# Router PSUM buffering and its hand-off in the pipelined mixture-of-experts phase of a GPS graph layer

A Trainium2 kernel in raw Bass, reviewed for correctness before it was run.

## The reference

~~~python
import numpy as np
import jax
import jax.numpy as jnp
def _softmax(x, axis=-1):
    return jax.nn.softmax(x, axis=axis)
def _gelu(x):
    return jax.nn.gelu(x, approximate=True)
def _silu(x):
    return jax.nn.silu(x)
def _sigmoid(x):
    return jax.nn.sigmoid(x)
def _layernorm(x, axis=-1, eps=1e-05):
    m = jnp.mean(x, axis=axis, keepdims=True)
    v = jnp.var(x, axis=axis, keepdims=True)
    return (x - m) / jnp.sqrt(v + eps)
def _scatter_add(tgt, idx, src, axis=0):
    return tgt.at[idx].add(src)
def _segment_sum(src, seg, n):
    return jax.ops.segment_sum(src, seg, n)
kernel_name = 'mk_gps_d1_gnn_r8_8de486'
def setup_inputs(seed: int=0):
    np.random.seed(seed)
    _w = jnp.asarray
    def _rec_inputs():
        import jax
        import jax.numpy as jnp
        _gk = jax.random.key(seed)
        x = -0.0002117 + 1 * jax.random.normal(jax.random.fold_in(_gk, 1), (6250, 512), jnp.float32)
        src = jax.random.randint(jax.random.fold_in(_gk, 2), (100000,), 0, 6250, jnp.int32)
        dst = jax.random.randint(jax.random.fold_in(_gk, 3), (100000,), 0, 6250, jnp.int32)
        _o = jnp.argsort(dst, stable=True)
        src = src[_o]
        dst = dst[_o]
        return (x, src, dst)
    x, src, dst = _rec_inputs()
    def _L0_gnn_setup():
        import jax, jax.numpy as jnp
        import numpy as np
        N_NODES = 6250
        DIM = 512
        N_EDGES = 20000
        key = jax.random.key(seed)
        k_x, k_e, k_ws, k_bs, k_wn, k_bn = jax.random.split(key, 6)
        scale = 1.0 / np.sqrt(DIM)
        return {'x': jax.random.normal(k_x, (N_NODES, DIM), dtype=jnp.float32), 'edge_index': jax.random.randint(k_e, (2, N_EDGES), 0, N_NODES, dtype=jnp.int64), 'self_w': jax.random.uniform(k_ws, (DIM, DIM), jnp.float32, -scale, scale), 'self_b': jax.random.uniform(k_bs, (DIM,), jnp.float32, -scale, scale), 'neigh_w': jax.random.uniform(k_wn, (DIM, DIM), jnp.float32, -scale, scale), 'neigh_b': jax.random.uniform(k_bn, (DIM,), jnp.float32, -scale, scale)}
    _L0_gnn_all = _L0_gnn_setup()
    _L0_gnn_in = {k: v for k, v in _L0_gnn_all.items() if k in ('self_w', 'self_b', 'neigh_w', 'neigh_b')}
    del _L0_gnn_all
    def _L0_mix_setup():
        import jax, jax.numpy as jnp
        import numpy as np
        EPS = 1e-06
        H = 8
        DH = 64
        LN_EPS = 1e-05
        def _layernorm(x, g, b):
            m = jnp.mean(x, axis=-1, keepdims=True)
            v = jnp.mean(jnp.square(x - m), axis=-1, keepdims=True)
            return (x - m) / jnp.sqrt(v + LN_EPS) * g + b
        def _flow_attention(x, Wq, bq, Wk, bk, Wv, bv, Wo, bo):
            B, L, D = x.shape
            S = L
            q = jax.nn.sigmoid((x @ Wq + bq).reshape(B, L, H, DH).transpose(0, 2, 1, 3))
            k = jax.nn.sigmoid((x @ Wk + bk).reshape(B, S, H, DH).transpose(0, 2, 1, 3))
            v = (x @ Wv + bv).reshape(B, S, H, DH).transpose(0, 2, 1, 3)
            sink_incoming = 1.0 / jnp.einsum('nhld,nhd->nhl', q + EPS, k.sum(axis=2) + EPS)
            source_outgoing = 1.0 / jnp.einsum('nhld,nhd->nhl', k + EPS, q.sum(axis=2) + EPS)
            conserved_sink = jnp.einsum('nhld,nhd->nhl', q + EPS, (k * source_outgoing[..., None]).sum(axis=2) + EPS)
            conserved_source = jnp.einsum('nhld,nhd->nhl', k + EPS, (q * sink_incoming[..., None]).sum(axis=2) + EPS)
            conserved_source = jnp.clip(conserved_source, -1.0, 1.0)
            sink_allocation = jax.nn.sigmoid(conserved_sink * (float(L) / float(S)))
            source_competition = jax.nn.softmax(conserved_source, axis=-1) * float(S)
            kv = jnp.einsum('nhld,nhlm->nhdm', k, v * source_competition[..., None])
            o = jnp.einsum('nhld,nhdm->nhlm', q * sink_incoming[..., None], kv)
            o = o * sink_allocation[..., None]
            o = o.transpose(0, 2, 1, 3).reshape(B, L, D)
            return o @ Wo + bo
        key = jax.random.key(seed)
        ks = jax.random.split(key, 16)
        B, L, D, F = (2, 2048, 512, 256)
        s = 0.02
        inp = {'x': jax.random.normal(ks[0], (B, L, D), dtype=jnp.float32), 'Wq': jax.random.normal(ks[1], (D, D), dtype=jnp.float32) * s, 'bq': jnp.zeros((D,), jnp.float32), 'Wk': jax.random.normal(ks[2], (D, D), dtype=jnp.float32) * s, 'bk': jnp.zeros((D,), jnp.float32), 'Wv': jax.random.normal(ks[3], (D, D), dtype=jnp.float32) * s, 'bv': jnp.zeros((D,), jnp.float32), 'Wo': jax.random.normal(ks[4], (D, D), dtype=jnp.float32) * s, 'bo': jnp.zeros((D,), jnp.float32), 'W1': jax.random.normal(ks[5], (D, F), dtype=jnp.float32) * s, 'b1': jnp.zeros((F,), jnp.float32), 'W2': jax.random.normal(ks[6], (F, D), dtype=jnp.float32) * s, 'b2': jnp.zeros((D,), jnp.float32), 'g1': jnp.ones((D,), jnp.float32), 'be1': jnp.zeros((D,), jnp.float32), 'g2': jnp.ones((D,), jnp.float32), 'be2': jnp.zeros((D,), jnp.float32)}
        return inp
    _L0_mix_all = _L0_mix_setup()
    _L0_mix_in = {k: v for k, v in _L0_mix_all.items() if k in ('Wq', 'bq', 'Wk', 'bk', 'Wv', 'bv', 'Wo', 'bo', 'W1', 'b1', 'W2', 'b2', 'g1', 'be1', 'g2', 'be2')}
    del _L0_mix_all
    def _L0_ffn_setup():
        import jax, jax.numpy as jnp
        import numpy as np
        B, T, D, F, E, K = (8, 1024, 512, 256, 8, 2)
        def _moe_forward(x, Wr, br, W1, b1, W2, b2):
            Bx, Tx, Dx = x.shape
            xf = x.reshape(-1, Dx)
            logits = xf @ Wr + br
            probs = jax.nn.softmax(logits, axis=-1)
            vals, idx = jax.lax.top_k(probs, K)
            cw = (jax.nn.one_hot(idx, E, dtype=x.dtype) * vals[..., None]).sum(axis=1)
            def body(acc, params):
                W1e, b1e, W2e, b2e, cwe = params
                h = jax.nn.relu(xf @ W1e + b1e)
                y = h @ W2e + b2e
                return (acc + cwe[:, None] * y, None)
            out, _ = jax.lax.scan(body, jnp.zeros_like(xf), (W1, b1, W2, b2, cw.T))
            return out.reshape(Bx, Tx, Dx)
        key = jax.random.key(seed)
        k0, k1, k2, k3 = jax.random.split(key, 4)
        s_d = 1.0 / np.sqrt(D)
        s_f = 1.0 / np.sqrt(F)
        return {'x': jax.random.normal(k0, (B, T, D), jnp.float32), 'Wr': jax.random.uniform(k1, (D, E), jnp.float32, -s_d, s_d), 'br': jnp.zeros((E,), jnp.float32), 'W1': jax.random.uniform(k2, (E, D, F), jnp.float32, -s_d, s_d), 'b1': jnp.zeros((E, F), jnp.float32), 'W2': jax.random.uniform(k3, (E, F, D), jnp.float32, -s_f, s_f), 'b2': jnp.zeros((E, D), jnp.float32)}
    _L0_ffn_all = _L0_ffn_setup()
    _L0_ffn_in = {k: v for k, v in _L0_ffn_all.items() if k in ('Wr', 'br', 'W1', 'b1', 'W2', 'b2')}
    del _L0_ffn_all
    return {'x': x, 'src': src, 'dst': dst, 'L0_gnn_self_w': _L0_gnn_in['self_w'], 'L0_gnn_self_b': _L0_gnn_in['self_b'], 'L0_gnn_neigh_w': _L0_gnn_in['neigh_w'], 'L0_gnn_neigh_b': _L0_gnn_in['neigh_b'], 'L0_mix_Wq': _L0_mix_in['Wq'], 'L0_mix_bq': _L0_mix_in['bq'], 'L0_mix_Wk': _L0_mix_in['Wk'], 'L0_mix_bk': _L0_mix_in['bk'], 'L0_mix_Wv': _L0_mix_in['Wv'], 'L0_mix_bv': _L0_mix_in['bv'], 'L0_mix_Wo': _L0_mix_in['Wo'], 'L0_mix_bo': _L0_mix_in['bo'], 'L0_mix_W1': _L0_mix_in['W1'], 'L0_mix_b1': _L0_mix_in['b1'], 'L0_mix_W2': _L0_mix_in['W2'], 'L0_mix_b2': _L0_mix_in['b2'], 'L0_mix_g1': _L0_mix_in['g1'], 'L0_mix_be1': _L0_mix_in['be1'], 'L0_mix_g2': _L0_mix_in['g2'], 'L0_mix_be2': _L0_mix_in['be2'], 'L0_ffn_Wr': _L0_ffn_in['Wr'], 'L0_ffn_br': _L0_ffn_in['br'], 'L0_ffn_W1': _L0_ffn_in['W1'], 'L0_ffn_b1': _L0_ffn_in['b1'], 'L0_ffn_W2': _L0_ffn_in['W2'], 'L0_ffn_b2': _L0_ffn_in['b2']}
def reference(x, src, dst, L0_gnn_self_w, L0_gnn_self_b, L0_gnn_neigh_w, L0_gnn_neigh_b, L0_mix_Wq, L0_mix_bq, L0_mix_Wk, L0_mix_bk, L0_mix_Wv, L0_mix_bv, L0_mix_Wo, L0_mix_bo, L0_mix_W1, L0_mix_b1, L0_mix_W2, L0_mix_b2, L0_mix_g1, L0_mix_be1, L0_mix_g2, L0_mix_be2, L0_ffn_Wr, L0_ffn_br, L0_ffn_W1, L0_ffn_b1, L0_ffn_W2, L0_ffn_b2):
    import jax
    import jax.numpy as jnp
    def _L0_gnn_ref(x, edge_index, self_w, self_b, neigh_w, neigh_b):
        import jax, jax.numpy as jnp
        import numpy as np
        N_NODES = 6250
        DIM = 512
        N_EDGES = 20000
        row, col = (edge_index[0], edge_index[1])
        agg = jax.ops.segment_sum(x[col], row, num_segments=x.shape[0])
        out = jnp.dot(x, self_w.T) + self_b + jnp.dot(agg, neigh_w.T) + neigh_b
        return jax.nn.relu(out)
    def _L0_mix_ref(x, Wq, bq, Wk, bk, Wv, bv, Wo, bo, W1, b1, W2, b2, g1, be1, g2, be2):
        import jax, jax.numpy as jnp
        import numpy as np
        EPS = 1e-06
        H = 8
        DH = 64
        LN_EPS = 1e-05
        def _layernorm(x, g, b):
            m = jnp.mean(x, axis=-1, keepdims=True)
            v = jnp.mean(jnp.square(x - m), axis=-1, keepdims=True)
            return (x - m) / jnp.sqrt(v + LN_EPS) * g + b
        def _flow_attention(x, Wq, bq, Wk, bk, Wv, bv, Wo, bo):
            B, L, D = x.shape
            S = L
            q = jax.nn.sigmoid((x @ Wq + bq).reshape(B, L, H, DH).transpose(0, 2, 1, 3))
            k = jax.nn.sigmoid((x @ Wk + bk).reshape(B, S, H, DH).transpose(0, 2, 1, 3))
            v = (x @ Wv + bv).reshape(B, S, H, DH).transpose(0, 2, 1, 3)
            sink_incoming = 1.0 / jnp.einsum('nhld,nhd->nhl', q + EPS, k.sum(axis=2) + EPS)
            source_outgoing = 1.0 / jnp.einsum('nhld,nhd->nhl', k + EPS, q.sum(axis=2) + EPS)
            conserved_sink = jnp.einsum('nhld,nhd->nhl', q + EPS, (k * source_outgoing[..., None]).sum(axis=2) + EPS)
            conserved_source = jnp.einsum('nhld,nhd->nhl', k + EPS, (q * sink_incoming[..., None]).sum(axis=2) + EPS)
            conserved_source = jnp.clip(conserved_source, -1.0, 1.0)
            sink_allocation = jax.nn.sigmoid(conserved_sink * (float(L) / float(S)))
            source_competition = jax.nn.softmax(conserved_source, axis=-1) * float(S)
            kv = jnp.einsum('nhld,nhlm->nhdm', k, v * source_competition[..., None])
            o = jnp.einsum('nhld,nhdm->nhlm', q * sink_incoming[..., None], kv)
            o = o * sink_allocation[..., None]
            o = o.transpose(0, 2, 1, 3).reshape(B, L, D)
            return o @ Wo + bo
        sa = _flow_attention(_layernorm(x, g1, be1), Wq, bq, Wk, bk, Wv, bv, Wo, bo)[0]
        x = x + sa
        h = _layernorm(x, g2, be2)
        h = jax.nn.gelu(h @ W1 + b1, approximate=False) @ W2 + b2
        return x + h
    def _L0_ffn_ref(x, Wr, br, W1, b1, W2, b2):
        import jax, jax.numpy as jnp
        import numpy as np
        B, T, D, F, E, K = (8, 1024, 512, 256, 8, 2)
        def _moe_forward(x, Wr, br, W1, b1, W2, b2):
            Bx, Tx, Dx = x.shape
            xf = x.reshape(-1, Dx)
            logits = xf @ Wr + br
            probs = jax.nn.softmax(logits, axis=-1)
            vals, idx = jax.lax.top_k(probs, K)
            cw = (jax.nn.one_hot(idx, E, dtype=x.dtype) * vals[..., None]).sum(axis=1)
            def body(acc, params):
                W1e, b1e, W2e, b2e, cwe = params
                h = jax.nn.relu(xf @ W1e + b1e)
                y = h @ W2e + b2e
                return (acc + cwe[:, None] * y, None)
            out, _ = jax.lax.scan(body, jnp.zeros_like(xf), (W1, b1, W2, b2, cw.T))
            return out.reshape(Bx, Tx, Dx)
        return _moe_forward(x, Wr, br, W1, b1, W2, b2)
    edge_index = jnp.stack([src, dst])
    xn = _layernorm(x, axis=-1)
    x = x + _L0_gnn_ref(xn, edge_index, L0_gnn_self_w, L0_gnn_self_b, L0_gnn_neigh_w, L0_gnn_neigh_b) + _L0_mix_ref(xn[None], L0_mix_Wq, L0_mix_bq, L0_mix_Wk, L0_mix_bk, L0_mix_Wv, L0_mix_bv, L0_mix_Wo, L0_mix_bo, L0_mix_W1, L0_mix_b1, L0_mix_W2, L0_mix_b2, L0_mix_g1, L0_mix_be1, L0_mix_g2, L0_mix_be2)[0]
    x = x + _L0_ffn_ref(_layernorm(x, axis=-1)[None], L0_ffn_Wr, L0_ffn_br, L0_ffn_W1, L0_ffn_b1, L0_ffn_W2, L0_ffn_b2)[0]
    return x
_drawn_inputs = setup_inputs
def setup_inputs(seed=0):
    import zlib
    import numpy as np
    out = dict(_drawn_inputs(seed))
    spreads = {'L0_mix_bq': (0.0, 2.0),
     'L0_mix_bk': (0.0, 2.0),
     'L0_mix_bv': (0.0, 0.605),
     'L0_mix_bo': (0.0, 0.361),
     'L0_mix_b1': (0.0, 0.8),
     'L0_mix_b2': (0.0, 0.372),
     'L0_mix_g1': (1.0, 0.6),
     'L0_mix_be1': (0.0, 0.8),
     'L0_mix_g2': (1.0, 0.6),
     'L0_mix_be2': (0.0, 2.0),
     'L0_ffn_br': (0.0, 0.533),
     'L0_ffn_b1': (0.0, 2.0),
     'L0_ffn_b2': (0.0, 0.636)}
    factors = {'L0_gnn_self_b': 8.0,
     'L0_gnn_neigh_b': 7.76,
     'L0_mix_Wq': 8.0,
     'L0_mix_Wk': 8.0,
     'L0_mix_Wv': 8.0,
     'L0_mix_Wo': 3.988,
     'L0_ffn_W1': 3.16}
    for name, (base, spread) in spreads.items():
        noise = np.random.default_rng([zlib.crc32(name.encode()), seed]).standard_normal(out[name].shape)
        drawn = base * np.exp(spread * noise) if base else spread * noise
        out[name] = jnp.asarray(drawn.astype(out[name].dtype))
    for name, factor in factors.items():
        out[name] = (out[name] * factor).astype(out[name].dtype)
    return out
~~~

## The kernel before

This version deadlocked:

~~~text
DeadlockException: Deadlock detected!
simulate(): machine quiescent with 31 timeline(s) still parked — deadlock:
  core 0 I-4123: parked on SemWait { wait: SyncWait { sync_type: semaphore, id: 146, ant_name: Some("f_mv5"), wait_mode: sem_ge_reg, wait_value: None, wait_reg: Some("Pool_tmp_4120") }, receive_overhead_ns: 35 }
  core 0 I-4181: parked on DeviceAcquire { device: Engine { engine: PE, component: WAIT_STAGE }, role: OTHER, parts: DeviceParts { mask: 65535, mode: 0 } }
  core 0 I-4181: parked on SemWait { wait: SyncWait { sync_type: semaphore, id: 156, ant_name: Some("f_cc"), wait_mode: sem_ge_reg, wait_value: None, wait_reg: Some("PE_tmp_4172") }, receive_overhead_ns: 29 }
  core 0 I-4182: parked on DeviceAcquire { device: Engine { engine: PE, component: WAIT_STAGE }, role: OTHER, parts: DeviceParts { mask: 65535, mode: 0 } }
  core 0 I-4183: parked on DeviceAcquire { device: Engine { engine: PE, component: WAIT_STAGE }, role: OTHER, parts: DeviceParts { mask: 65535, mode: 0 } }
  core 0 I-4184: parked on DeviceAcquire { device: Engine { engine: PE, component: WAIT_STAGE }, role: OTHER, parts: DeviceParts { mask: 65535, mode: 0 } }
  core 0 I-4185: parked on DeviceAcquire { device: Engine { engine: PE, component: WAIT_STAGE }, role: OTHER, parts: DeviceParts { mask: 65535, mode: 0 } }
  core 0 I-4186: parked on DeviceAcquire { device: Engine { engine: PE, component: WAIT_STAGE }, role: OTHER, parts: DeviceParts { mask: 65535, mode: 0 } }
[cut]
~~~

Parts that the change does not touch are left out, as marked.

~~~python
from contextlib import ExitStack
import concourse.bass as bass
from concourse import mybir
F32 = mybir.dt.float32
F32R = mybir.dt.float32r
I32 = mybir.dt.int32
U32 = mybir.dt.uint32
ALU = mybir.AluOpType
ACT = mybir.ActivationFunctionType
AX = mybir.AxisListType
P = 128
EPS_LN = 1e-5
EPS_FLOW = 1e-6
class Flow:
    def __init__(self, sem, n=1):
        self.sem, self.n, self.credit = sem, n, 2 * n
    def after(self, t, k=None):
        return self.n * t + self.credit + (self.n if k is None else k)
    def freed(self, t):
        return self.n * t + self.n
class Transfers:
    def __init__(self, sems, k=1, credit=1):
# ... lines 23 to 47 left out
def gps_layer_kernel(nc, x, src, dst, self_wT, self_b, neigh_wT, neigh_b, Wq, bq, Wk, bk, Wv, bv, Wo, bo,
                     W1, b1, W2, b2, g1, be1, g2, be2, Wr, br, E1, e1b, E2, e2b, out):
    N, D = x.shape
    EDGES = src.shape[0]
    TILES = (N + P - 1) // P
    NP = TILES * P
    TAIL = N - (TILES - 1) * P
    C = D // P
    H = 8
    DH = D // H
    HID = W1.shape[1]
    HC = HID // P
    EXPERTS = E1.shape[0]
    EP = 125
    EJ = EDGES // EP
    PAIR = 2 * P
    PAIRS = (EDGES - TILES) // PAIR + TILES + 1
    PAIRS += -PAIRS % 4
    ETILES = 2 * PAIRS
    NOROW = 200
# ... lines 68 to 72 left out
    def dram(name, shape, dt=F32):
        return nc.dram_tensor(name, shape, dt, kind="Internal").ap()
# ... lines 75 to 85 left out
    def sem(name):
        live.append(nc.alloc_semaphore(name=name))
# ... lines 88 to 98 left out
    class Scope:
        def __init__(self):
            self.stack = ExitStack()
        def sb(self, name, shape, dt=F32):
            return self.stack.enter_context(nc.sbuf_tensor(name, shape, dt))
        def ps(self, name, shape, dt=F32):
            return self.stack.enter_context(nc.psum_tensor(name, shape, dt))
        def two(self, name, shape, dt=F32):
            return [self.sb(f"{name}{s}", shape, dt) for s in range(2)]
        def close(self):
            self.stack.close()
    def split_products(eng, bank, hi, lo, whi, wlo, n):
        last = None
        for c in range(n):
# ... lines 113 to 116 left out
    with top:
        G = Scope()
        ident = G.sb("ident", [P, P])
        ones = G.sb("ones", [P, P])
        zeros = G.sb("zeros", [P, D])
# ... lines 122 to 129 left out
        A = Scope()
# ... lines 131 to 139 left out
        S = Scope()
# ... lines 141 to 158 left out
        past = S.sb("past", [P, PAIRS])
        ps_bias = S.ps("ps_bias", [P, 4, D])
        ps_e = S.ps("ps_e", [P, D])
        ps_e2 = S.ps("ps_e2", [P, D])
        s_cons = sem("s_cons")
        s_consd = sem("s_consd")
# ... lines 165 to 179 left out
        with nc.Block() as block:
# ... lines 181 to 200 left out
            def _(e):
                e.memset(ones[:, :], 1.0).then_inc(s_cons, 1)
                e.memset(ident[:, :], 0.0).then_inc(s_cons, 1)
                e.memset(zeros[:, :], 0.0).then_inc(s_cons, 1)
                e.memset(eps_c, EPS_LN).then_inc(s_cons, 1)
# ... lines 206 to 217 left out
                e.wait_ge(s_cons, 12)
                e.affine_select(out=ident[:, :], in_=ident[:, :], compare_op=ALU.not_equal, fill=1.0, base=0,
                                pattern=[[-1, P]], channel_multiplier=1).then_inc(s_consd, 1)
                e.affine_select(out=upper[:, :], in_=ones[:, :], compare_op=ALU.is_gt, fill=0.0, base=0,
# ... lines 222 to 316 left out
        B = Scope()
        X = B.two("X", [P, D])
        XN = B.two("XN", [P, D])
        XH = B.two("XH", [P, C, P], F32R)
        XL = B.two("XL", [P, C, P], F32R)
# ... lines 322 to 326 left out
        SO = B.two("SO", [P, D])
        YO = B.two("YO", [P, D])
        QT = B.two("QT", [P, D])
        KT = B.two("KT", [P, D])
        Q = B.two("Q", [P, D])
        K = B.two("K", [P, D])
        V = B.two("V", [P, D])
# ... lines 334 to 336 left out
        PT = [B.ps(f"PT{s}", [P, C, P]) for s in range(2)]
        PB = {n: B.ps(f"PB_{n}", [P, D]) for n in names}
# ... lines 339 to 359 left out
        with nc.Block() as block:
# ... lines 361 to 454 left out
            def _(e):
                def front(t, s):
                    e.wait_ge(f_xn.sem, f_xn.after(t))
                    e.wait_ge(f_lo.sem, f_lo.freed(t))
                    for c in range(C):
                        mm = e.transpose(PT[s][:, c, :], XN[s][:, c * P:(c + 1) * P], ident[:, :])
                    mm.then_inc(f_pt.sem, 1)
                def back(t, s):
                    e.wait_ge(f_lo.sem, f_lo.after(t))
                    for n in names:
                        ready = {"q": (f_pre, 1), "k": (f_pre, 2)}.get(n, (f_made[n], 1))
                        e.wait_ge(ready[0].sem, ready[0].after(t - 1, ready[1]))
                        split_products(e, PB[n][:, :], XH[s], XL[s], whi[n], wlo[n], C).then_inc(f_prod.sem, 1)
                two_stages(e, TILES, front, back)
            @block.scalar
# ... lines 470 to 487 left out
        M = Scope()
# ... lines 489 to 497 left out
        SCAT = 8
# ... lines 499 to 501 left out
        Q = Cs.two("Qc", [P, D])
        K = Cs.two("Kc", [P, D])
        V = Cs.two("Vc", [P, D])
        QA = Cs.two("QA", [P, D])
        KA = Cs.two("KA", [P, D])
        QS = Cs.two("QSc", [P, D])
        VE = Cs.two("VE", [P, D])
# ... lines 509 to 523 left out
        PQ = Cs.ps("PQ", [P, D])
        PK = Cs.ps("PK", [P, D])
        PSI = Cs.ps("PSI", [P, D])
        PSO = Cs.ps("PSO", [P, D])
        PKV = Cs.ps("PKV", [P, C, P])
        PW = [Cs.ps(f"PW{s}", [P, D]) for s in range(2)]
# ... lines 530 to 746 left out
        R = Scope()
        agg = R.sb("agg", [P, TILES * D])
        Ds = Scope()
        GRP = 8
# ... lines 751 to 757 left out
        PA = [[Ds.ps(f"PA{s}_{p}", [P, D]) for p in range(GRP // 2)] for s in range(2)]
# ... lines 759 to 840 left out
        PR = Es1.ps("PR", [P, 2, D])
        PR2 = Es1.ps("PR2", [P, D])
        s_in4 = sem("s_in4")
        s_mm4 = sem("s_mm4")
# ... lines 845 to 886 left out
        X = Es.two("Xe", [P, D])
        Y = Es.two("Ye", [P, D])
        QS = Es.two("QSe", [P, D])
        U = Es.two("Ue", [P, D])
        QH = Es.two("QH", [P, C, P], F32R)
        QL = Es.two("QL", [P, C, P], F32R)
        UH = Es.two("UH", [P, C, P], F32R)
        UL = Es.two("UL", [P, C, P], F32R)
        HG = Es.two("HG", [P, HC, P])
        HH = Es.two("HH", [P, HC, P], F32R)
        HL = Es.two("HL", [P, HC, P], F32R)
# ... lines 898 to 901 left out
        PTQ = [Es.ps(f"PTQ{s}", [P, C, P]) for s in range(2)]
        PTU = [Es.ps(f"PTU{s}", [P, C, P]) for s in range(2)]
        PO = Es.ps("PO", [P, D])
        PH = Es.ps("PH", [P, HC, P])
        PF = Es.ps("PF", [P, D])
# ... lines 907 to 930 left out
        with nc.Block() as block:
# ... lines 932 to 938 left out
                    e.wait_ge(f_u.sem, f_u.freed(t))
                    e.wait_ge(f_sum.sem, f_sum.freed(t))
                    e.dma_start(Y[s][:, :], tile_rows(xn_d, t)).then_inc(xn_in.sems[s], 16)
                    e.wait_ge(x1_out.sems[s], x1_out.freed(t, s))
                    e.dma_start(X[s][0:rows, :], tile_rows(x, t, rows)).then_inc(x_in.sems[s], 16)
                def store(t, s):
                    e.wait_ge(f_x1.sem, f_x1.after(t))
                    e.dma_start(tile_rows(x1_d, t), X[s][:, :]).then_inc(x1_out.sems[s], 16)
                two_stages(e, TILES, load, store)
                for s in range(2):
                    e.wait_ge(x1_out.sems[s], x1_out.after(TILES - 1 - s, (TILES - 1 - s) % 2))
            @block.gpsimd
            def _(e):
                def front(t, s):
                    e.wait_ge(xn_in.sems[s], xn_in.after(t, s))
                    e.tensor_tensor(Y[s][:, :], Y[s][:, :], rows2[:, 0, :], ALU.add).then_inc(f_xnb.sem, 1)
                    e.wait_ge(f_mv.sem, f_mv.after(t))
                    e.tensor_tensor(sc[:, :], mv[s][:, 1:2], eps_c, ALU.add).then_inc(f_rs.sem, 1)
                    e.wait_ge(f_rs.sem, f_rs.after(t, 1))
                    e.tensor_tensor(rs[s][:, :], sc[:, :], mhalf, ALU.pow).then_inc(f_rs.sem, 1)
                def back(t, s):
                    e.wait_ge(f_relu.sem, f_relu.after(t))
                    e.tensor_tensor(X[s][:, :], X[s][:, :], Y[s][:, :], ALU.add).then_inc(f_sum.sem, 1)
                    e.wait_ge(f_sum.sem, f_sum.after(t, 1))
                    e.tensor_tensor(X[s][:, :], X[s][:, :], rows2[:, 1, :], ALU.add).then_inc(f_sum.sem, 1)
                two_stages(e, TILES, front, back)
            @block.tensor
            def _(e):
                def front(t, s):
                    e.wait_ge(qs_in.sems[s], qs_in.after(t, s))
                    e.wait_ge(f_ql.sem, f_ql.freed(t))
                    for c in range(C):
                        mm = e.transpose(PTQ[s][:, c, :], QS[s][:, c * P:(c + 1) * P], ident[:, :])
                    mm.then_inc(f_tq.sem, 1)
                    e.wait_ge(f_ql.sem, f_ql.after(t))
                    e.wait_ge(f_y.sem, f_y.after(t - 1))
                    split_products(e, PO[:, :], QH[s], QL[s], wmix_hi, wmix_lo, C).then_inc(f_po.sem, 1)
                def back(t, s):
                    e.wait_ge(f_u.sem, f_u.after(t))
                    e.wait_ge(f_ul.sem, f_ul.freed(t))
                    for c in range(C):
                        mm = e.transpose(PTU[s][:, c, :], U[s][:, c * P:(c + 1) * P], ident[:, :])
                    mm.then_inc(f_tu.sem, 1)
                    e.wait_ge(f_ul.sem, f_ul.after(t))
                    e.wait_ge(f_hg.sem, f_hg.after(t - 1))
                    for m in range(HC):
                        mm = split_products(e, PH[:, m, :], w1_hi[:, :, m * P:(m + 1) * P],
                                            w1_lo[:, :, m * P:(m + 1) * P], UH[s], UL[s], C)
                    mm.then_inc(f_ph.sem, 1)
                    e.wait_ge(f_hl.sem, f_hl.after(t))
                    e.wait_ge(f_x1.sem, f_x1.after(t - 1))
                    split_products(e, PF[:, :], HH[s], HL[s], w2_hi, w2_lo, HC).then_inc(f_pf.sem, 1)
                two_stages(e, TILES, front, back)
            @block.scalar
            def _(e):
                def front(t, s):
                    e.wait_ge(f_tq.sem, f_tq.after(t))
                    e.wait_ge(f_po.sem, f_po.freed(t))
                    e.activation(QH[s][:, :, :], PTQ[s][:, :, :], ACT.Copy).then_inc(f_qh.sem, 1)
                def back(t, s):
                    e.wait_ge(f_tu.sem, f_tu.after(t))
                    e.wait_ge(f_ph.sem, f_ph.freed(t))
                    e.activation(UH[s][:, :, :], PTU[s][:, :, :], ACT.Copy).then_inc(f_uh.sem, 1)
                    e.wait_ge(f_ph.sem, f_ph.after(t))
                    e.wait_ge(f_hl.sem, f_hl.freed(t))
                    for m in range(HC):
                        e.activation(HG[s][:, m, :], PH[:, m, :], ACT.Gelu, bias=b1_col[:, m:m + 1])\
                            .then_inc(f_hg.sem, 1)
                    e.wait_ge(f_hg.sem, f_hg.after(t))
                    e.wait_ge(f_pf.sem, f_pf.freed(t))
                    e.activation(HH[s][:, :, :], HG[s][:, :, :], ACT.Copy).then_inc(f_hh.sem, 1)
                two_stages(e, TILES, front, back)
            @block.vector
            def _(e):
                def front(t, s):
                    e.wait_ge(f_qh.sem, f_qh.after(t))
                    e.tensor_tensor(QL[s][:, :, :], PTQ[s][:, :, :], QH[s][:, :, :].bitcast(F32), ALU.subtract)\
                        .then_inc(f_ql.sem, 1)
                    e.wait_ge(x_in.sems[s], x_in.after(t, s))
                    e.scalar_tensor_tensor(out=X[s][:, :], in0=agg[:, bass.ds(t * D, D)], scalar=0.0,
                                           in1=X[s][:, :], op0=ALU.max, op1=ALU.add).then_inc(f_relu.sem, 1)
                    e.wait_ge(f_po.sem, f_po.after(t))
                    e.wait_ge(f_xnb.sem, f_xnb.after(t))
                    e.tensor_tensor(Y[s][:, :], PO[:, :], Y[s][:, :], ALU.add).then_inc(f_y.sem, 1)
                    e.wait_ge(f_y.sem, f_y.after(t))
                    e.bn_stats(stats[s][:, :], Y[s][:, :]).then_inc(f_st.sem, 1)
                    e.wait_ge(f_st.sem, f_st.after(t))
                    e.memset(pace[:, 0:1], 0.0)
                    e.bn_aggr(mv[s][:, :], stats[s][:, :]).then_inc(f_mv.sem, 1)
                    e.wait_ge(f_rs.sem, f_rs.after(t))
                    e.wait_ge(f_tu.sem, f_tu.freed(t))
                    e.tensor_scalar(U[s][:, :], Y[s][:, :], mv[s][:, 0:1], rs[s][:, :], ALU.subtract, ALU.mult)\
                        .then_inc(f_u.sem, 1)
                def back(t, s):
                    e.wait_ge(f_uh.sem, f_uh.after(t))
                    e.tensor_tensor(UL[s][:, :, :], PTU[s][:, :, :], UH[s][:, :, :].bitcast(F32), ALU.subtract)\
                        .then_inc(f_ul.sem, 1)
                    e.wait_ge(f_hh.sem, f_hh.after(t))
                    e.tensor_tensor(HL[s][:, :, :], HG[s][:, :, :], HH[s][:, :, :].bitcast(F32), ALU.subtract)\
                        .then_inc(f_hl.sem, 1)
                    e.wait_ge(f_pf.sem, f_pf.after(t))
                    e.wait_ge(f_sum.sem, f_sum.after(t))
                    e.tensor_tensor(X[s][:, :], PF[:, :], X[s][:, :], ALU.add).then_inc(f_x1.sem, 1)
                two_stages(e, TILES, front, back)
        Es.close()
        R.close()
        M.close()
        Fs = Scope()
        e1_hi = Fs.sb("e1_hi", [P, EXPERTS, C, HID], F32R)
        e1_lo = Fs.sb("e1_lo", [P, EXPERTS, C, HID], F32R)
        e2_hi = Fs.sb("e2_hi", [P, EXPERTS, HC, D], F32R)
        e2_lo = Fs.sb("e2_lo", [P, EXPERTS, HC, D], F32R)
        wr_hi = Fs.sb("wr_hi", [P, C, EXPERTS], F32R)
        wr_lo = Fs.sb("wr_lo", [P, C, EXPERTS], F32R)
        e1b_col = Fs.sb("e1b_col", [P, EXPERTS * HC])
        e2b_sb = Fs.sb("e2b_sb", [EXPERTS, D])
        br_rows = Fs.sb("br_rows", [P, EXPERTS])
        row_of = Fs.sb("row_of", [EXPERTS, EXPERTS, P])
        expert_no = Fs.sb("expert_no", [P, EXPERTS])
        Fs1 = Scope()
        rawm = Fs1.two("rawm", [P, C * HID])
        wr_raw = Fs1.sb("wr_raw", [P, C, EXPERTS])
        br_raw = Fs1.sb("br_raw", [1, EXPERTS])
        PB0 = Fs1.ps("PB0", [P, D])
        s_in5 = [sem(f"s_in5{s}") for s in range(2)]
        s_small5 = sem("s_small5")
        s_hi5 = sem("s_hi5")
        s_lo5 = sem("s_lo5")
        s_mm5 = sem("s_mm5")
        s_c5 = sem("s_c5")
        s_v5 = sem("s_v5")
        loads = [(e1_hi, e1_lo, E1, n) for n in range(EXPERTS)] + [(e2_hi, e2_lo, E2, n) for n in range(EXPERTS)]
        with nc.Block() as block:
            @block.sync
            def _(e):
                e.dma_start(wr_raw[:, :, :], Wr.rearrange("(c p) n -> p c n", p=P)).then_inc(s_small5, 16)
                e.dma_start(br_raw[:, :], br.rearrange("(a n) -> a n", a=1)).then_inc(s_small5, 16)
                e.dma_start(e1b_col[:, :], e1b).then_inc(s_small5, 16)
                e.dma_start(e2b_sb[:, :], e2b).then_inc(s_small5, 16)
                for i, (_, _, w, n) in enumerate(loads):
                    if i >= 2:
                        e.wait_ge(s_lo5, i - 1)
                    e.dma_start(rawm[i % 2][:, :].rearrange("p (c n) -> p c n", n=w.shape[2]),
                                w[n].rearrange("(c p) n -> p c n", p=P)).then_inc(s_in5[i % 2], 16)
            @block.gpsimd
            def _(e):
                e.iota(expert_no[:, :], pattern=[[1, EXPERTS]], base=0, channel_multiplier=0,
                       allow_small_or_imprecise_dtypes=True)
                e.memset(row_of[:, :, :], 0.0).then_inc(s_c5, 1)
                e.wait_ge(s_c5, 1)
                e.affine_select(out=row_of[:, :, :], in_=row_of[:, :, :], compare_op=ALU.not_equal, fill=1.0,
                                base=0, pattern=[[-1, EXPERTS], [0, P]], channel_multiplier=1).then_inc(s_c5, 1)
            @block.tensor
            def _(e):
                e.wait_ge(s_small5, 16 * 4)
                e.matmul(PB0[:, 0:EXPERTS], ones[0:1, :], br_raw[:, :], start=True, stop=True).then_inc(s_mm5, 1)
            @block.scalar
            def _(e):
                e.wait_ge(s_small5, 16 * 4)
                e.activation(wr_hi[:, :, :], wr_raw[:, :, :], ACT.Copy).then_inc(s_hi5, 1)
                for i, (hi, _, w, n) in enumerate(loads):
                    e.wait_ge(s_in5[i % 2], 16 * (i // 2 + 1))
                    e.activation(hi[:, n, :, :].rearrange("p c n -> p (c n)"), rawm[i % 2][:, :], ACT.Copy)\
                        .then_inc(s_hi5, 1)
            @block.vector
            def _(e):
                e.wait_ge(s_hi5, 1)
                e.tensor_tensor(wr_lo[:, :, :], wr_raw[:, :, :], wr_hi[:, :, :].bitcast(F32), ALU.subtract)
                e.wait_ge(s_mm5, 1)
                e.tensor_copy(br_rows[:, :], PB0[:, 0:EXPERTS])
                for i, (hi, lo, w, n) in enumerate(loads):
                    e.wait_ge(s_hi5, i + 2)
                    e.tensor_tensor(lo[:, n, :, :].rearrange("p c n -> p (c n)"), rawm[i % 2][:, :],
                                    hi[:, n, :, :].rearrange("p c n -> p (c n)").bitcast(F32), ALU.subtract)\
                        .then_inc(s_lo5, 1)
        Fs1.close()
        X = Fs.two("Xf", [P, D])
        Z = Fs.two("Zf", [P, D])
        OUT = Fs.two("OUT", [P, D])
        ZH = Fs.two("ZH", [P, C, P], F32R)
        ZL = Fs.two("ZL", [P, C, P], F32R)
        stats = Fs.two("stats_f", [P, 6])
        mv = Fs.two("mv_f", [P, 2])
        rs = Fs.two("rs_f", [P, 1])
        sc = Fs.sb("sc_f", [P, 1])
        logits = Fs.two("logits", [P, EXPERTS])
        best = Fs.two("best", [P, EXPERTS])
        neg = Fs.two("neg", [P, 1])
        expd = Fs.two("expd", [P, EXPERTS])
        total = Fs.two("total", [P, 1])
        prob = Fs.two("prob", [P, EXPERTS])
        order = Fs.two("order", [P, EXPERTS], U32)
        order_f = Fs.two("order_f", [P, 2])
        second = Fs.two("second", [P, EXPERTS])
        cw = Fs.two("cw", [P, EXPERTS])
        cwT = Fs.two("cwT", [EXPERTS, P])
        HR = Fs.two("HR", [P, HC, P])
        HS = Fs.two("HS", [P, HC, P])
        HSH = Fs.two("HSH", [P, HC, P], F32R)
        HSL = Fs.two("HSL", [P, HC, P], F32R)
        PTZ = Fs.ps("PTZ", [P, C, P])
        PLG = Fs.ps("PLG", [P, D])
        PCW = Fs.ps("PCW", [P, EXPERTS, P])
        PHX = [Fs.ps(f"PHX{s}", [P, HC, P]) for s in range(2)]
        POUT = Fs.ps("POUT", [P, D])
        x_in, out_out = transfers("x_in5"), transfers("out_out")
        f_st = flow("f_st5")
        f_mv = flow("f_mv5")
        f_rs = flow("f_rs5", 2)
        f_z = flow("f_z")
        f_tz = flow("f_tz")
        f_zh = flow("f_zh")
        f_zl = flow("f_zl")
        f_lg = flow("f_lg")
        RT = 12
        f_rt = flow("f_rt", RT)
        f_ex = flow("f_ex")
        f_ct = flow("f_ct")
        f_cc = flow("f_cc")
        f_cb = flow("f_cb")
        f_ph = flow("f_ph5", EXPERTS)
        f_hr = flow("f_hr", EXPERTS * HC)
        f_hs = flow("f_hs", EXPERTS)
        f_hh = flow("f_hh5", EXPERTS)
        f_hl = flow("f_hl5", EXPERTS)
        f_po = flow("f_po5", EXPERTS)
        f_out = flow("f_out")
        flows = [x_in, out_out, f_st, f_mv, f_rs, f_z, f_tz, f_zh, f_zl, f_lg, f_rt, f_ex, f_ct, f_cc, f_cb, f_ph,
                 f_hr, f_hs, f_hh, f_hl, f_po, f_out]
        with nc.Block() as block:
            @block.sync
            def _(e):
                give_credit(e, flows)
                def load(t, s):
                    e.wait_ge(f_out.sem, f_out.freed(t))
                    e.dma_start(X[s][:, :], tile_rows(x1_d, t)).then_inc(x_in.sems[s], 16)
                def store(t, s):
                    rows = rows_of(t)
                    e.wait_ge(f_out.sem, f_out.after(t))
                    e.dma_start(tile_rows(out, t, rows), OUT[s][0:rows, :]).then_inc(out_out.sems[s], 16)
                two_stages(e, TILES, load, store)
                for s in range(2):
                    e.wait_ge(out_out.sems[s], out_out.after(TILES - 1 - s, (TILES - 1 - s) % 2))
            @block.gpsimd
            def _(e):
                def front(t, s):
                    e.wait_ge(f_mv.sem, f_mv.after(t))
                    e.tensor_tensor(sc[:, :], mv[s][:, 1:2], eps_c, ALU.add).then_inc(f_rs.sem, 1)
                    e.wait_ge(f_rs.sem, f_rs.after(t, 1))
                    e.tensor_tensor(rs[s][:, :], sc[:, :], mhalf, ALU.pow).then_inc(f_rs.sem, 1)
                two_stages(e, TILES, front, nothing)
            @block.tensor
            def _(e):
                def front(t, s):
                    e.wait_ge(f_z.sem, f_z.after(t))
                    e.wait_ge(f_zl.sem, f_zl.after(t - 1))
                    for c in range(C):
                        mm = e.transpose(PTZ[:, c, :], Z[s][:, c * P:(c + 1) * P], ident[:, :])
                    mm.then_inc(f_tz.sem, 1)
                    e.wait_ge(f_zl.sem, f_zl.after(t))
                    e.wait_ge(f_cc.sem, f_cc.after(t - 1))
                    split_products(e, PLG[:, 0:EXPERTS], ZH[s], ZL[s], wr_hi, wr_lo, C).then_inc(f_lg.sem, 1)
                def back(t, s):
                    e.wait_ge(f_rt.sem, f_rt.after(t))
                    e.transpose(PLG[0:EXPERTS, P:2 * P], cw[s][:, :], ident[:, :]).then_inc(f_ct.sem, 1)
                    e.wait_ge(f_cc.sem, f_cc.after(t))
                    e.wait_ge(f_hs.sem, f_hs.after(t - 1))
                    for n in range(EXPERTS):
                        mm = e.matmul(PCW[:, n, :], row_of[:, n, :], cwT[s][:, :], start=True, stop=True)
                    mm.then_inc(f_cb.sem, 1)
                    e.wait_ge(f_out.sem, f_out.after(t - 1))
                    e.matmul(POUT[:, :], cwT[s][:, :], e2b_sb[:, :], start=True, stop=False)
                    for n in range(EXPERTS + 1):
                        if n < EXPERTS:
                            e.wait_ge(f_hr.sem, f_hr.after(t - 1, HC * (EXPERTS + n - 1)) if n < 2 else
                                      f_hr.after(t, HC * (n - 1)))
                            for m in range(HC):
                                mm = split_products(e, PHX[n % 2][:, m, :], e1_hi[:, n, :, m * P:(m + 1) * P],
                                                    e1_lo[:, n, :, m * P:(m + 1) * P], ZH[s], ZL[s], C)
                            mm.then_inc(f_ph.sem, 1)
                        if n:
                            k = n - 1
                            e.wait_ge(f_hl.sem, f_hl.after(t, n))
                            for m in range(HC):
                                for a, b in ((HSH, e2_hi), (HSH, e2_lo), (HSL, e2_hi)):
                                    mm = e.matmul(POUT[:, :], a[k % 2][:, m, :], b[:, k, m, :], start=False,
                                                  stop=(n == EXPERTS and m == HC - 1 and a is HSL))
                            mm.then_inc(f_po.sem, 1)
                two_stages(e, TILES, front, back)
            @block.scalar
            def _(e):
                def front(t, s):
                    e.wait_ge(f_tz.sem, f_tz.after(t))
                    e.wait_ge(f_ph.sem, f_ph.freed(t))
                    e.activation(ZH[s][:, :, :], PTZ[:, :, :], ACT.Copy).then_inc(f_zh.sem, 1)
                def back(t, s):
                    e.wait_ge(f_rt.sem, f_rt.after(t, 3))
                    e.activation(expd[s][:, :], logits[s][:, :], ACT.Exp, bias=neg[s][:, :])\
                        .then_inc(f_ex.sem, 1)
                    for n in range(EXPERTS + 1):
                        if n < EXPERTS:
                            e.wait_ge(f_ph.sem, f_ph.after(t, n + 1))
                            e.wait_ge(f_hs.sem, f_hs.after(t - 1, EXPERTS + n - 1) if n < 2 else f_hs.after(t, n - 1))
                            for m in range(HC):
                                e.activation(HR[n % 2][:, m, :], PHX[n % 2][:, m, :], ACT.Relu,
                                             bias=e1b_col[:, n * HC + m:n * HC + m + 1]).then_inc(f_hr.sem, 1)
                        if n:
                            k = n - 1
                            e.wait_ge(f_hs.sem, f_hs.after(t, n))
                            e.wait_ge(f_po.sem, f_po.after(t - 1, EXPERTS + k - 1) if k < 2 else f_po.after(t, k - 1))
                            e.activation(HSH[k % 2][:, :, :], HS[k % 2][:, :, :], ACT.Copy).then_inc(f_hh.sem, 1)
                two_stages(e, TILES, front, back)
            @block.vector
            def _(e):
                def front(t, s):
                    e.wait_ge(x_in.sems[s], x_in.after(t, s))
                    e.bn_stats(stats[s][:, :], X[s][:, :]).then_inc(f_st.sem, 1)
                    e.wait_ge(f_st.sem, f_st.after(t))
                    e.memset(pace[:, 0:1], 0.0)
                    e.bn_aggr(mv[s][:, :], stats[s][:, :]).then_inc(f_mv.sem, 1)
                    e.wait_ge(f_rs.sem, f_rs.after(t))
                    e.wait_ge(f_tz.sem, f_tz.freed(t))
                    e.tensor_scalar(Z[s][:, :], X[s][:, :], mv[s][:, 0:1], rs[s][:, :], ALU.subtract, ALU.mult)\
                        .then_inc(f_z.sem, 1)
                    e.wait_ge(f_zh.sem, f_zh.after(t))
                    e.tensor_tensor(ZL[s][:, :, :], PTZ[:, :, :], ZH[s][:, :, :].bitcast(F32), ALU.subtract)\
                        .then_inc(f_zl.sem, 1)
                def back(t, s):
                    step = [0]
                    def did(ins, wait=True):
                        step[0] += 1
                        ins.then_inc(f_rt.sem, 1)
                        if wait:
                            e.wait_ge(f_rt.sem, f_rt.after(t, step[0]))
                            e.memset(pace[:, 0:1], 0.0)
                    e.wait_ge(f_lg.sem, f_lg.after(t))
                    did(e.tensor_tensor(logits[s][:, :], PLG[:, 0:EXPERTS], br_rows[:, :], ALU.add))
                    did(e.max(best[s][:, :], logits[s][:, :]))
                    did(e.tensor_scalar(neg[s][:, :], best[s][:, 0:1], -1.0, None, ALU.mult), wait=False)
                    e.wait_ge(f_ex.sem, f_ex.after(t))
                    did(e.tensor_reduce(total[s][:, :], expd[s][:, :], AX.X, ALU.add))
                    did(e.reciprocal(total[s][:, :], total[s][:, :]))
                    did(e.tensor_scalar(prob[s][:, :], expd[s][:, :], total[s][:, :], None, ALU.mult))
                    did(e.max(best[s][:, :], prob[s][:, :]))
                    did(e.max_index(order[s][:, :], best[s][:, :], prob[s][:, :]))
                    did(e.tensor_copy(order_f[s][:, :], order[s][:, 0:2]))
                    did(e.tensor_scalar(second[s][:, :], expert_no[:, :], order_f[s][:, 1:2], best[s][:, 1:2],
                                        ALU.is_equal, ALU.mult), wait=False)
                    did(e.tensor_scalar(cw[s][:, :], expert_no[:, :], order_f[s][:, 0:1], best[s][:, 0:1],
                                        ALU.is_equal, ALU.mult))
                    did(e.tensor_tensor(cw[s][:, :], cw[s][:, :], second[s][:, :], ALU.add), wait=False)
                    assert step[0] == RT
                    e.wait_ge(f_ct.sem, f_ct.after(t))
                    e.tensor_copy(cwT[s][:, :], PLG[0:EXPERTS, P:2 * P]).then_inc(f_cc.sem, 1)
                    e.wait_ge(f_cb.sem, f_cb.after(t))
                    for n in range(EXPERTS + 1):
                        if n < EXPERTS:
                            e.wait_ge(f_hr.sem, f_hr.after(t, HC * (n + 1)))
                            e.wait_ge(f_hl.sem, f_hl.after(t - 1, EXPERTS + n - 1) if n < 2 else f_hl.after(t, n - 1))
                            e.tensor_tensor(HS[n % 2][:, :, :], HR[n % 2][:, :, :],
                                            PCW[:, n, :].unsqueeze(1).broadcast_to([P, HC, P]), ALU.mult)\
                                .then_inc(f_hs.sem, 1)
                        if n:
                            k = n - 1
                            e.wait_ge(f_hh.sem, f_hh.after(t, n))
                            e.tensor_tensor(HSL[k % 2][:, :, :], HS[k % 2][:, :, :],
                                            HSH[k % 2][:, :, :].bitcast(F32), ALU.subtract).then_inc(f_hl.sem, 1)
                    e.wait_ge(f_po.sem, f_po.after(t))
                    e.wait_ge(out_out.sems[s], out_out.freed(t, s))
                    e.tensor_tensor(OUT[s][:, :], POUT[:, :], X[s][:, :], ALU.add).then_inc(f_out.sem, 1)
                two_stages(e, TILES, front, back)
        Fs.close()
        G.close()
_INS = ['x', 'src', 'dst', 'L0_gnn_self_w', 'L0_gnn_self_b', 'L0_gnn_neigh_w', 'L0_gnn_neigh_b', 'L0_mix_Wq',
        'L0_mix_bq', 'L0_mix_Wk', 'L0_mix_bk', 'L0_mix_Wv', 'L0_mix_bv', 'L0_mix_Wo', 'L0_mix_bo', 'L0_mix_W1',
        'L0_mix_b1', 'L0_mix_W2', 'L0_mix_b2', 'L0_mix_g1', 'L0_mix_be1', 'L0_mix_g2', 'L0_mix_be2', 'L0_ffn_Wr',
        'L0_ffn_br', 'L0_ffn_W1', 'L0_ffn_b1', 'L0_ffn_W2', 'L0_ffn_b2']
_TURNED = ('L0_gnn_self_w', 'L0_gnn_neigh_w')
_COLUMNS = ('L0_mix_g1', 'L0_mix_be1', 'L0_mix_g2', 'L0_mix_be2', 'L0_mix_b1', 'L0_ffn_b1')
def kernel(**inputs):
    import numpy as _np
    import concourse.bacc as _bacc
    from concourse import mybir as _mybir
    from concourse.bass_utils import run_bass_kernel_spmd as _run
    nc = _bacc.Bacc("TRN2", target_bir_lowering=False, num_devices=1)
    arrays, args = {}, []
    for name in _INS:
        a = _np.asarray(inputs[name])
        if name in _COLUMNS:
            a = a.reshape(-1, P).T
        a = _np.ascontiguousarray(a.T if name in _TURNED else a)
        arrays[f"in_{name}_dram"] = a
        args.append(nc.dram_tensor(f"in_{name}_dram", a.shape, _mybir.dt.from_np(a.dtype), kind="ExternalInput").ap())
    args.append(nc.dram_tensor("out_0_dram", arrays["in_x_dram"].shape, F32, kind="ExternalOutput").ap())
    gps_layer_kernel(nc, *args)
    r = _run(nc, [arrays], core_ids=[0])
    return r.results[0]["out_0_dram"]
~~~

## The change

The last phase of the kernel normalises each 128-row tile, routes it to the top two of eight experts, runs the experts and adds the residual. It is a two-stage software pipeline in which every engine issues the next tile's front before the current tile's back. The change gives the router scratch `PLG` one PSUM tensor per tile parity. The tensor engine's front now waits for the routing steps of two tiles ago instead of the previous tile's `f_cc`, so it can run ahead of the current tile's back.

~~~diff
--- before.py
+++ after.py
@@ -1136,9 +1136,9 @@
         HS = Fs.two("HS", [P, HC, P])
         HSH = Fs.two("HSH", [P, HC, P], F32R)
         HSL = Fs.two("HSL", [P, HC, P], F32R)
         PTZ = Fs.ps("PTZ", [P, C, P])
-        PLG = Fs.ps("PLG", [P, D])
+        PLG = [Fs.ps(f"PLG{s}", [P, D]) for s in range(2)]
         PCW = Fs.ps("PCW", [P, EXPERTS, P])
         PHX = [Fs.ps(f"PHX{s}", [P, HC, P]) for s in range(2)]
         POUT = Fs.ps("POUT", [P, D])
         x_in, out_out = transfers("x_in5"), transfers("out_out")
@@ -1195,13 +1195,13 @@
                     for c in range(C):
                         mm = e.transpose(PTZ[:, c, :], Z[s][:, c * P:(c + 1) * P], ident[:, :])
                     mm.then_inc(f_tz.sem, 1)
                     e.wait_ge(f_zl.sem, f_zl.after(t))
-                    e.wait_ge(f_cc.sem, f_cc.after(t - 1))
-                    split_products(e, PLG[:, 0:EXPERTS], ZH[s], ZL[s], wr_hi, wr_lo, C).then_inc(f_lg.sem, 1)
+                    e.wait_ge(f_rt.sem, f_rt.freed(t))
+                    split_products(e, PLG[s][:, 0:EXPERTS], ZH[s], ZL[s], wr_hi, wr_lo, C).then_inc(f_lg.sem, 1)
                 def back(t, s):
                     e.wait_ge(f_rt.sem, f_rt.after(t))
-                    e.transpose(PLG[0:EXPERTS, P:2 * P], cw[s][:, :], ident[:, :]).then_inc(f_ct.sem, 1)
+                    e.transpose(PLG[s][0:EXPERTS, P:2 * P], cw[s][:, :], ident[:, :]).then_inc(f_ct.sem, 1)
                     e.wait_ge(f_cc.sem, f_cc.after(t))
                     e.wait_ge(f_hs.sem, f_hs.after(t - 1))
                     for n in range(EXPERTS):
                         mm = e.matmul(PCW[:, n, :], row_of[:, n, :], cwT[s][:, :], start=True, stop=True)
@@ -1271,9 +1271,9 @@
                         if wait:
                             e.wait_ge(f_rt.sem, f_rt.after(t, step[0]))
                             e.memset(pace[:, 0:1], 0.0)
                     e.wait_ge(f_lg.sem, f_lg.after(t))
-                    did(e.tensor_tensor(logits[s][:, :], PLG[:, 0:EXPERTS], br_rows[:, :], ALU.add))
+                    did(e.tensor_tensor(logits[s][:, :], PLG[s][:, 0:EXPERTS], br_rows[:, :], ALU.add))
                     did(e.max(best[s][:, :], logits[s][:, :]))
                     did(e.tensor_scalar(neg[s][:, :], best[s][:, 0:1], -1.0, None, ALU.mult), wait=False)
                     e.wait_ge(f_ex.sem, f_ex.after(t))
                     did(e.tensor_reduce(total[s][:, :], expd[s][:, :], AX.X, ALU.add))
@@ -1288,9 +1288,9 @@
                                         ALU.is_equal, ALU.mult))
                     did(e.tensor_tensor(cw[s][:, :], cw[s][:, :], second[s][:, :], ALU.add), wait=False)
                     assert step[0] == RT
                     e.wait_ge(f_ct.sem, f_ct.after(t))
-                    e.tensor_copy(cwT[s][:, :], PLG[0:EXPERTS, P:2 * P]).then_inc(f_cc.sem, 1)
+                    e.tensor_copy(cwT[s][:, :], PLG[s][0:EXPERTS, P:2 * P]).then_inc(f_cc.sem, 1)
                     e.wait_ge(f_cb.sem, f_cb.after(t))
                     for n in range(EXPERTS + 1):
                         if n < EXPERTS:
                             e.wait_ge(f_hr.sem, f_hr.after(t, HC * (n + 1)))
~~~

## The check

The check is the build for the chip, then a run in the instruction-level simulator with its race detector on. The run must end, and the outputs must be finite and agree with the reference within bounds. The ways it can end:

A. it passes
B. a data race: two accesses to the same memory (SBUF, PSUM or DRAM) that nothing orders, a PSUM bank conflict among them
C. a semaphore race: a wait that different increments can meet, or an increment or clear that is not ordered with a wait and can change what the wait sees
D. deadlock or hang: instructions wait on each other for ever, whether the build finds the cycle, the simulator stops, or the run times out
E. NaN or inf turns up in an output or on the way
F. wrong values: finite, but they differ from the reference by more than the check allows
G. a read of memory that was never written or still holds another tile's data, or an access out of bounds
H. the build refuses the kernel: no space, an operand or instruction that the hardware rules do not allow, or a check of the builder such as low-precision accumulation
I. the chip stops the program with an error

## The review, before the run

**Stage order and the old cycle.** The dump shows PE parked on `f_cc` through a loop register, and Pool parked on `f_mv5`. This fits each engine issuing front(t+1) before back(t). The old front(t+1) waited for `f_cc` of trip t. DVE produces that only after `f_ct`, which PE issues in back(t), behind the parked wait.

**New wait.** `f_rt.freed(t)` is 12t+12 against a credit of 24.
- t=0 needs 12 and t=1 needs 24, so credit alone meets both.
- t=2 needs 36, which is trip 0's twelve steps. PE has already waited for that in back(0) with `f_rt.after(0)` = 36, so it cannot block.
- After the credit only DVE increments `f_rt`.

**Other front waits.** Each needs only fronts up to t+1 or backs up to t-1.
- ACT's `f_ph.freed(t+1)` needs PE back(t-1).
- The load's `f_out.freed(t+1)` needs DVE back(t-1).
- `f_zl`, `f_zh`, `f_tz`, `f_rs` and `f_mv` come from fronts.

**Expert loop, not reached before.**
- PE issues PHX(n) before waiting for `f_hl.after(t, n)`.
- ACT issues Relu(n) before HSH(n-1), and DVE issues HS(n) before HSL(n-1).
- At t=0, n=0 the waits are `f_hr` 30 of 32 credit, and `f_hs`, `f_hl` and `f_po` 15 of 16 each. At n=1 they equal the credit.
- For n≥2, PHX(n) needs 2(n-1) relus, which is expert n-2 finished. HR, HS and HSH follow the same distance of two. No cycle found.

**PLG ordering.**
- Logits of trip t-2 are read at step 1 of `f_rt`.
- The `cwT` copy of trip t-2 is covered by PE's own `f_cc.after(t-2)` in back(t-2), which precedes front(t).
- While DVE reads `PLG[s]`, PE front(t+1) writes the other bank.
- The transpose into columns 128:256 follows all twelve steps. All four uses of `PLG` now carry `[s]`.

**PSUM space.** PTZ 1, PLG 2, PCW 2, PHX 2 and POUT 1 make 8 banks, exactly the 16 KiB per partition that the Trainium skill's PSUM page gives. The `PA` phase already takes eight full banks while G, M and R are open, so nothing else holds PSUM. If small tensors were packed, `PHX0` and `PHX1` would share a bank and PE would collide with ACT. However, `PF` follows the half-bank `PH` in the previous phase, and packing would make it straddle two banks; that phase ran. Padding is therefore likely.

**Other buffers.**
- PTZ: rewritten after `f_zl.after(t-1)`, which also covers ACT's read through `f_zh`. Safe.
- ZH/ZL: rewritten after `f_ph.freed`; the router product is earlier on PE. Safe.
- PCW: rewritten after `f_hs.after(t-1)`. POUT: after `f_out.after(t-1)`. Safe.
- `cwT`: rewritten two trips later, after `f_po`. `cw`: after `f_ct`. `expd`, `logits`, `neg`: covered by `f_ex` and `f_rt`. Safe.
- X and OUT: guarded by `f_out.freed` and `out_out.freed`. Safe.
- Routing has twelve `did` calls. The three without a wait are followed by `f_ex`, by step 11's cumulative wait, or by `f_ct`. Safe.

**PSUM accumulation.** POUT's open group is alone in its bank. The two PHX groups in one bank run one after the other, so the second `start` cannot lose a partial sum. The router product's `start` and the transpose do not overlap as accumulations.

**Values.** `row_of` is one where partition equals expert, so PCW broadcasts `cw[token, n]`. The bias column `n*HC+m` matches the reshaped `b1`. `cw @ b2` opens POUT and X adds the residual. Top-2 probabilities are not renormalised, as in the reference. The hi/lo split keeps logits close to fp32.

**Least trust.** The values of the earlier phases, partly hidden and not yet compared with the reference because the run never ended. After that, PHX bank padding.

A 0.75, B 0.06, C 0.02, D 0.04, E 0.01, F 0.08, G 0.01, H 0.02, I 0.01.

Forecast: A.

## The result

The version passed the check.

## Why

**The old cycle.** The listing leaves out `two_stages`, but the dump fits an order in which each engine issues the front of a tile before the back of the previous one. In PE's code order, the front of tile 1 comes first, with `f_cc.after(t - 1)`. The back of tile 0 comes second, with the transpose that raises `f_ct`.

The vector engine raises `f_cc` only after `e.wait_ge(f_ct.sem, f_ct.after(t))`. So PE waited for a copy whose trigger stood behind PE's own wait. `f_cc.after(0)` is 3 and the credit is 2, so credit could not meet it.

The dump shows PE parked on `f_cc` and Pool on `f_mv5`. The latter fits a vector engine stuck in a back, with Pool, which runs only fronts, ahead of it. The two versions differ only in this wait and in `PLG`, so the pass decides that this was the cycle.

**The new wait.** `f_rt.freed(t)` is 12t + 12, and the credit is 24. Tile 0 needs 12 and tile 1 needs 24, so credit meets both. Tile 2 needs 36, which is `f_rt.after(0)`, and PE's back of tile 0 has already waited for that. Once the credit is given the line can therefore never block, and under this order it adds nothing to what PE knows.

**What keeps `PLG` ordered.** The two banks do the work. When PE writes tile t+1's logits, the vector engine may still be reading tile t's at its first `did`. `PLG[s]` sends the two to different tensors.

The last reader of `PLG[s]` from two tiles ago is the `cwT` copy. `f_rt` does not cover that copy, because it follows all twelve steps. It is covered by `e.wait_ge(f_cc.sem, f_cc.after(t))` in PE's back of that tile, which precedes the front that reuses the bank.

**Slips that would break it (not run).**
- The new wait with a single `PLG` would leave PE's write of tile t+1 unordered against the vector engine's read of tile t: a race on one bank.
- Two `PLG` tensors with the old `f_cc.after(t - 1)` would keep the cycle, since the second bank changes no wait.

**Code the deadlock had hidden.** The expert loop keeps a distance of two.
- `PHX[n % 2]` waits for the relus of expert n-2.
- `HR` waits on `f_hs`, `HS` on `f_hl` and `HSH` on `f_po`, each for the same expert.
- At tile 0, the first two experts need 30 and 32 of 32 on `f_hr`, and 15 and 16 of 16 on the other three, so credit covers them.

**Space.** `PTZ` 1, `PLG` 2, `PCW` 2, `PHX` 2 and `POUT` 1 make eight banks when `PHX` tensors are padded to a bank each. The build accepted the allocation, and no bank conflict was reported.

**Not settled.** The bodies of `two_stages` and `give_credit`, and part of that of `split_products`, are left out, so the order and the credit are read from the dump and from `Flow`. The margin of the numerical agreement is not shown.

## On a chip

No run on a chip is shown. By the Trainium skill's ScalarE page, the hardware `Exp` measured up to 165 ULP off on inputs in [1, 2), and its tables compute to at most 187 ULP over [-10, 10], so two nearly equal router probabilities could in principle rank differently from the reference. How close any row comes to such a tie is not shown.

## The review in hindsight

The forecast was right. The step that decided it was the count of the new wait: 12 and 24 from credit, then 36, together with the remark that PE "has already waited for that in back(0)". That closed the deadlock question for this wait by a line of code.

The second deciding step was separating two readers of `PLG`. The review did not let `f_rt` stand for both. It found that the `cwT` copy is ordered by PE's own `f_cc.after(t-2)` in the earlier back.

It also traced the expert loop, which no earlier run was known to have passed, and gave the first-tile credit numbers. The padding of `PHX` was only inferred, from `PF` following the half-bank `PH` in a phase that had run, and the review said so. No real flaw shows.

## What to carry to other kernels

In a pipeline where each engine issues the next front before the current back, check that no wait in a front needs the other engine's work that depends on the same engine's current back. When such a wait is moved to an older trip, the buffer needs a second copy (in PSUM, in another bank or quadrant) unless some other wait orders the two, because the old wait was also what kept the writer off the reader. List every reader of that buffer, not only the one the new semaphore counts, and find the line that orders the last of them. Then trace the code behind the old deadlock, since it may never have run.
